# Multi-layer graph attention with feed-forward blocks and normalisation over batched graphs

A Trainium2 kernel in raw Bass, and a series of changes to it. Each change is traced through the code, then its result is given.

The kernel runs U = 3G units, one per layer and group of T = 4 graphs, as a software pipeline in which step s works on units s - 2 to s + 3. A first attention layer is spread over four stages, early to end, and its results go through DRAM scratch to the later layers. Five engine programs each run their own `body` through `steps`: 31 unrolled steps, a `Fori` loop over the middle, and an unrolled tail. The tensor engine accumulates in PSUM with high and low float32r halves, ACT does exponentials, Gelu and copies, Vector does statistics and low halves, Pool does scaling and masks, and the sync queue moves data. Only explicit semaphores order the engines, with most thresholds computed by `st.nth` and `st.nth0`.

## The inputs

The reference program's inputs, by name, type and shape:

~~~text
x: float32 [128, 128, 256]
adj: int32 [128, 128, 128]
L0_gnn_W_fc: float32 [32, 256]
L0_gnn_W_attn: float32 [1, 64]
L1_gnn_attn_w: float32 [3, 512]
L1_gnn_attn_b: float32 [3]
L1_gnn_W1: float32 [3, 256, 1024]
L1_gnn_b1: float32 [3, 1024]
L1_gnn_W2: float32 [3, 1024, 256]
L1_gnn_b2: float32 [3, 256]
L1_gnn_g1: float32 [3, 256]
L1_gnn_beta1: float32 [3, 256]
L1_gnn_g2: float32 [3, 256]
L1_gnn_beta2: float32 [3, 256]
~~~

## The kernel

This version passes the check below. Parts that the changes do not touch are left out, as marked.

~~~python
from contextlib import ExitStack
import concourse.bass as bass
from concourse import mybir
ALU = mybir.AluOpType
ACT = mybir.ActivationFunctionType
AX = mybir.AxisListType.X
F32 = mybir.dt.float32
F32R = mybir.dt.float32r
BF16 = mybir.dt.bfloat16
I32 = mybir.dt.int32
P = 128
T = 4
EPS = 1e-5
SLOPE = 0.2
BIG = 2.0 ** 100
class Step:
    def __init__(self, s, off=0, off0=0):
        self.s, self.off, self.off0 = s, off, off0
    def nth(self, unit, per=1, j=None):
        return unit * per + (per if j is None else j) + self.off * per
    def nth0(self, group, per=1, j=None):
        return group * per + (per if j is None else j) + self.off0 * per
def build(nc, x, adj, w_fc, w_attn0, attn_w, attn_b, w1, b1, w2, b2, g1, beta1, g2, beta2, out):
    B, N, D = x.shape
    L = w1.shape[0]
    F = w1.shape[2]
    O = w_fc.shape[0]
    K1 = D // P
    C = F // P
    G = B // T
    CH = 8
    PER = L * CH
    FILL = 7
    U = L * G
    assert N == P and K1 == 2 and C == 8 and L == 3 and G % CH == 0
    def layer(n):
        return n % PER // CH
    def group(n):
        return n // PER * CH + n % CH
# ... lines 40 to 42 left out
    xs_u = nc.dram_tensor("x_scratch", (L * G, P, T, D), F32, kind="Internal").ap()
    r_u = nc.dram_tensor("r_scratch", (G, P, T, D), F32, kind="Internal").ap()
    m_u = nc.dram_tensor("m_scratch", (G, P, T, P // 2), I32, kind="Internal").ap()
    ctx = ExitStack()
    with ctx:
        def sb(name, shape, dt=F32):
            return ctx.enter_context(nc.sbuf_tensor(name, shape, dt))
        def sem(name):
            return ctx.enter_context(nc.semaphore(name))
# ... lines 52 to 65 left out
        a_col = sb("a_col", [O, 2])
        v_row = sb("v_row", [P, 2, D])
        ident = sb("ident", [P, P])
        ident_b = sb("ident_b", [P, P], BF16)
        eye_i = sb("eye_i", [P, P], I32)
        neg_half = sb("neg_half", [P, T])
        spare = sb("spare", [P, 2])
        xb = [sb(f"xb{i}", [P, T, D]) for i in range(2)]
        hb = [sb(f"hb{i}", [P, T, D]) for i in range(2)]
        zt_hi = sb("zt_hi", [P, K1, T * P], F32R)
        zt_lo = sb("zt_lo", [P, K1, T * P], F32R)
        g_hi = sb("g_hi", [P, C, T * P], F32R)
        g_lo = sb("g_lo", [P, C, T * P], F32R)
# ... lines 79 to 124 left out
        HC = C // 2
        raw1 = [xb, [ub, vb]]
        raw2 = [hb, [xo, elu_r]]
        bank = [ctx.enter_context(nc.psum_tensor(f"bank{i}", [P, 512], F32)) for i in range(4)]
        ps_y = bank[2:4]
        turn = [0, 1, 2, 3, 0, 2, 1, 3]
        ps_s = ctx.enter_context(nc.psum_tensor("ps_s", [P, T * P], F32))
        ps_s0 = ctx.enter_context(nc.psum_tensor("ps_s0", [P, T * P], F32))
        ps_u = [ctx.enter_context(nc.psum_tensor(f"ps_u{i}", [P, 512], F32)) for i in range(2)]
# ... lines 134 to 218 left out
        def live(u):
            return 0 <= u < U
        def early_step(v):
            return v - FILL if v < CH else 2 + L * (v - CH)
        stage_of = {early_step(v) + j: {} for v in range(G) for j in range(4)}
        for v in range(G):
            for j in range(4):
                stage_of[early_step(v) + j][j] = v
        def early(s):
            return stage_of.get(s, {}).get(0)
        def middle(s):
            return stage_of.get(s, {}).get(1)
        def late(s):
            return stage_of.get(s, {}).get(2)
        def end(s):
            return stage_of.get(s, {}).get(3)
        def residual_x(v):
            return xin[1] if v < CH else xin[0]
        def made(v):
            return xin[1] if v < CH else h0[v % 2]
        POOL_LOW = (2, 5)
        def low_done(eng, st, s, c):
            own = [b for b in range(c + 1) if b in POOL_LOW]
            eng.wait_ge(g_lo_ready, st.nth(s, C - len(POOL_LOW), c + 1 - len(own)))
            if own:
                eng.wait_ge(g_lo_pool, st.nth(s, len(POOL_LOW), len(own)))
        def pick(units, st, u):
            if isinstance(st.off, int):
                return units[u]
            return units[bass.ds(st.off0 + u, 1)].rearrange("o n t d -> (o n) t d")
        def steps(eng, body, rest, s_rest):
            for s in range(-FILL, PER):
                if s == s_rest:
                    rest()
                body(Step(s))
            n = G // CH - 2
            with eng.Fori(0, n) as i:
                i = nc.s_assert_within(i, 0, n - 1, skip_runtime_bounds_check_because="the loop ends before n")
                for s in range(PER, 2 * PER):
                    body(Step(s, i * PER, i * CH))
            for s in range(U - PER, U + 2):
                body(Step(s))
        block = ctx.enter_context(nc.Block())
        @block.sync
        def _(sp):
            def spread(v):
                return v.partition_broadcast(P)
# ... lines 266 to 274 left out
            def raw_weights(l):
                if l >= 2:
                    sp.wait_ge(w_hi_ready, 2 * K1 * (l - 1))
                    sp.wait_ge(w_ready, 2 * K1 * (l - 1))
                    sp.wait_ge(b1_ps, l - 1)
                for k in range(K1):
                    sp.dma_start(raw1[l % 2][k].rearrange("p t d -> p (t d)"),
                                 w1[l, k * P:(k + 1) * P, :]).then_inc(w_in[l], 16)
                    sp.dma_start(raw2[l % 2][k][:, :, :], w2[l].rearrange("(c p) d -> p c d", p=P)[
                        :, k * HC:(k + 1) * HC, :]).then_inc(w_in[l], 16)
            def rest():
                raw_weights(2)
                sp.wait_ge(w_ready, 2 * K1 * 2)
                sp.wait_ge(w_hi_ready, 2 * K1 * 2)
                sp.dma_start(xo[:, 0:L, :], spread(b2)).then_inc(rows_in, 16)
                sp.dma_start(bb_row[:, :, :], spread(beta1)).then_inc(rows_in, 16)
                sp.dma_start(aw_row[:, :, :], spread(attn_w)).then_inc(rows_in, 16)
                sp.dma_start(ab_col[:, :], spread(attn_b)).then_inc(rows_in, 16)
                sp.dma_start(g1_row[:, :, :], spread(g1)).then_inc(rows_in, 16)
                sp.dma_start(g2_row[:, :, :], spread(g2)).then_inc(rows_in, 16)
                sp.dma_start(beta2_row[:, :, :], spread(beta2)).then_inc(rows_in, 16)
            raw_weights(0)
            raw_weights(1)
            def body(st):
                s = st.s
                v0, v1, v2, v3 = early(s), middle(s), late(s), end(s)
                if v0 is not None:
                    if v0 > CH:
                        sp.wait_ge(x1_ready, st.nth0(v0 - 1))
                    elif v0:
                        sp.wait_ge(h0_ready, st.nth0(v0 - 1))
                    sp.dma_start(xin[0][:, :, :], pick(x_u, st, v0)).then_inc(xin_in, 16)
                if s == -3:
                    sp.wait_ge(w_hi_ready, 2 * K1 * L)
                    sp.wait_ge(w_ready, 2 * K1 * L)
                    sp.wait_ge(b1_ps, L)
                if live(s + 3):
                    if live(s + 2):
                        sp.wait_ge(scores_ready, st.nth(s + 2))
                    sp.dma_start(m1[(s + 3) % 2][:, :, :].bitcast(I32), pick(m_u, st, group(s + 3))).then_inc(m_in, 16)
                    if layer(s + 3) == 0 and (group(s + 3) < CH or group(s + 3) == G - 1):
                        sp.wait_ge(h_out, 16 * st.nth0(group(s + 3)))
                    if live(s + 1):
                        sp.wait_ge(u_done, st.nth(s + 1))
                    sp.dma_start(xb[(s + 3) % 2][:, :, :],
                                 pick(xs_u, st, layer(s + 3) * G + group(s + 3))).then_inc(x_in, 16)
                if live(s - 2):
                    if s >= PER and live(s + 4) and layer(s + 4) == 0 and group(s + 4) % CH == CH - 1:
                        sp.wait_ge(h_out, 16 * st.nth0(group(s + 4)))
                    sp.wait_ge(xo_ready, st.nth(s - 2))
                    l, g = layer(s - 2), group(s - 2)
                    dst = pick(out_u, st, g) if l == L - 1 else pick(xs_u, st, (l + 1) * G + g)
                    sp.dma_start(dst, xo[:, :, :]).then_inc(y_out, 16)
                if live(s - 1) and layer(s - 1) == L - 1:
                    sp.dma_start(xin[1][:, :, :], pick(r_u, st, group(s - 1))).then_inc(r_in, 16)
                if v0 is not None:
                    if live(s):
                        sp.wait_ge(g_lo_pool, st.nth(s, 2))
                    if v0:
                        sp.wait_ge(masks0_ready, st.nth0(v0 - 1))
                        sp.wait_ge(masks_sum, st.nth0(v0 - 1))
                    sp.dma_start(adj_i[:, :, :], pick(adj_u, st, v0)).then_inc(adj_in, 16)
                if v3 is not None:
                    sp.wait_ge(r_out, 16 * st.nth0(v3))
                    sp.wait_ge(m_out, 16 * st.nth0(v3))
                    sp.wait_ge(x_made, st.nth0(v3))
                    sp.dma_start(pick(xs_u, st, v3), made(v3)[:, :, :]).then_inc(h_out, 16)
                if v2 is not None and v2 < CH:
                    if v2:
                        sp.wait_ge(h_out, 16 * st.nth0(v2 - 1))
                    sp.dma_start(xin[1][:, :, :], pick(x_u, st, v2)).then_inc(xr_in, 16)
                if v1 is not None:
                    sp.wait_ge(masks_ready, st.nth0(v1))
                    sp.dma_start(pick(m_u, st, v1), m_new[:, :, :].bitcast(I32)).then_inc(m_out, 16)
                if v2 is not None:
                    sp.wait_ge(x1_ready, st.nth0(v2))
                    sp.dma_start(pick(r_u, st, v2), elu_r[:, :, :]).then_inc(r_out, 16)
            steps(sp, body, rest, -FILL + 1)
            sp.wait_ge(y_out, 16 * U)
            sp.wait_ge(r_out, 16 * G)
            sp.wait_ge(h_out, 16 * G)
            sp.wait_ge(m_out, 16 * G)
        @block.tensor
        def _(pe):
# ... lines 359 to 363 left out
            def bias_shift(l):
                pe.wait_ge(w_in[l], 16 * 2 * K1)
                if l == 2:
                    pe.wait_ge(b1_ready, 1)
                for c in range(C):
                    for k in range(K1):
                        mm = pe.matmul(bank[0][:, l * C + c:l * C + c + 1],
                                       raw1[l % 2][k].rearrange("p t d -> p (t d)")[:, c * P:(c + 1) * P],
                                       beta1_col[:, l, k:k + 1], start=(k == 0), stop=(k == K1 - 1))
                mm.then_inc(b1_ps, 1)
            bias_shift(0)
            bias_shift(1)
            pe.wait_ge(ident_ready, 2)
            def score_rows(scores, mask, dot, done):
                for t in range(T):
                    pe.matmul(scores[:, t * P:(t + 1) * P], dot[:, 1, t:t + 1].to_broadcast((P, P)), ident[:, :],
                              is_transpose=True, start=(t == 0), stop=True, skip_group_check=True)
                pe.matmul(scores[:, :], ident_b[:, :], mask.rearrange("p t m -> p (t m)"),
                          start=False, stop=True, skip_group_check=True).then_inc(done, 1)
            def bank_read(st, s, c):
                if c in POOL_LOW:
                    pe.wait_ge(gelu_done, st.nth(s, C, c + 1))
                else:
                    pe.wait_ge(g_lo_ready, st.nth(s, C - 2, c + 1 - sum(b < c for b in POOL_LOW)))
            def turn_weights(dst, done):
                for t in range(T):
                    mm = pe.transpose(dst[:, t * P:(t + 1) * P], e1[:, t, :], ident[:, :])
                mm.then_inc(done, 1)
            def aggregate(weights, rows, done):
                for t in range(T):
                    pe.matmul(ps_u[t // 2][:, t % 2 * D:(t % 2 + 1) * D], weights[:, t, :], rows[:, t, :],
                              start=True, stop=True).then_inc(done, 1)
            def body(st):
                s = st.s
                v1, v2 = middle(s), late(s)
                l = layer(s)
                def hidden(c):
                    if not live(s):
                        return
                    if s == c == 0 and isinstance(st.off, int):
                        pe.wait_ge(w_hi_ready, 2 * K1 * L)
                        pe.wait_ge(w_ready, 2 * K1 * L)
                        pe.wait_ge(b1_ready, 2)
                    if c == 0:
                        pe.wait_ge(zt_hi_ready, st.nth(s))
                        pe.wait_ge(zt_lo_ready, st.nth(s))
                    if bank[turn[c]] in ps_y and c < 4 and live(s - 1):
                        pe.wait_ge(v_done, st.nth(s - 1, 2, turn[c] - 1))
                    if c >= 4:
                        bank_read(st, s, turn[:4].index(turn[c]))
                    n = 0
                    for k in range(K1):
                        for w, z in ((w1_hi, zt_hi), (w1_hi, zt_lo), (w1_lo, zt_hi)):
                            mm = pe.matmul(bank[turn[c]][:, :], w[:, l, k, c * P:(c + 1) * P], z[:, k, :],
                                           start=(n == 0), stop=(n == 3 * K1 - 1))
                            n += 1
                    mm.then_inc(ff1_done, 1)
                def second(r):
# ... lines 422 to 425 left out
                    for c in range(C):
                        if r == 0:
                            low_done(pe, st, s, c)
                        y = ps_y[r // 2][:, r % 2 * D:(r % 2 + 1) * D]
                        for n, (g, w) in enumerate(((g_hi, w2_hi), (g_hi, w2_lo), (g_lo, w2_hi))):
                            mm = pe.matmul(y, g[:, c, r * P:(r + 1) * P], w[:, l, c, :],
                                           start=(c == 0 and n == 0), stop=(c == C - 1 and n == 2))
                    mm.then_inc(ff2_done, 1)
                hidden(0)
                if live(s + 1):
                    pe.wait_ge(et_ready, st.nth(s + 1))
                    if late(s - 1) is not None:
                        pe.wait_ge(elu_parts, st.nth0(late(s - 1)))
                    if live(s):
                        pe.wait_ge(zt_lo_ready, st.nth(s))
                    aggregate(et, xb[(s + 1) % 2], agg_done)
                hidden(1)
                if live(s + 2):
                    pe.wait_ge(dots_ready, st.nth(s + 2, 2 * T))
                    pe.wait_ge(m_in, 16 * st.nth(s + 2))
                    if live(s + 1):
                        pe.wait_ge(et_ready, st.nth(s + 1))
                    score_rows(ps_s, m1[s % 2][:, :, :], dots[s % 2], scores_ready)
                if v2 is not None:
                    pe.wait_ge(e0_ready, st.nth0(v2))
                    turn_weights(ps_s0, et0_ps)
                hidden(2)
                hidden(3)
                if v1 is not None:
                    pe.wait_ge(dots0_ready, st.nth0(v1, 2 * T))
                    pe.wait_ge(masks0_ready, st.nth0(v1))
                    if v1:
                        pe.wait_ge(et0_ready, st.nth0(v1 - 1))
                    score_rows(ps_s0, m0[:, :, :], dots0, scores0_ready)
                for c in range(4, C):
                    hidden(c)
                if live(s + 1):
                    pe.wait_ge(z_ready, st.nth(s + 1))
                    for k in range(K1):
                        for t in range(T):
                            mm = pe.transpose(ps_u[k][:, t * P:(t + 1) * P], ub[:, t, k * P:(k + 1) * P], ident[:, :])
                    mm.then_inc(zt_ps, 1)
                second(0)
# ... lines 469 to 483 left out
        def _(act):
            def high_halves(l):
                act.wait_ge(w_in[l], 16 * 2 * K1)
                for k in range(K1):
                    act.activation(w1_hi[:, l, k, :], raw1[l % 2][k].rearrange("p t d -> p (t d)"), ACT.Copy,
                                   scale=g1_col[:, l, k:k + 1]).then_inc(w_hi_ready, 1)
                    act.activation(w2_hi[:, l, k * HC:(k + 1) * HC, :], raw2[l % 2][k][:, :, :],
                                   ACT.Copy).then_inc(w_hi_ready, 1)
            act.wait_ge(const_in, 16 * 5)
            high_halves(0)
            high_halves(1)
            act.wait_ge(w_ready, 2 * K1 * 2)
            act.wait_ge(b1_ready, 1)
            def exps(scores, cols):
                for t in range(T):
                    src = scores[:, t * P:(t + 1) * P]
                    act.activation(e1[:, t, :], src, ACT.Exp, bias=cols[:, 0, t:t + 1])
                    a = act.activation(e2[:, t, :], src, ACT.Exp, bias=cols[:, 1, t:t + 1], scale=SLOPE)
                return a
            def norm_relu(dst, src, rs, nm):
                for t in range(T):
                    a = act.activation(dst[:, t, :], src[:, t, :], ACT.Relu, bias=nm[:, t:t + 1], scale=rs[:, t:t + 1])
                return a
            def body(st):
                s = st.s
                v0, v1, v2, v3 = early(s), middle(s), late(s), end(s)
                def turned0():
                    if v2 is not None:
                        act.wait_ge(et0_ps, st.nth0(v2))
                        if v2:
                            act.wait_ge(agg0_done, st.nth0(v2 - 1, T))
                        act.activation(et0.rearrange("p t m -> p (t m)"), ps_s0[:, :], ACT.Copy).then_inc(et0_ready, 1)
                if live(s):
                    for c in range(C):
# ... lines 518 to 524 left out
                        else:
                            full = g_full
                            if c == POOL_LOW[0] and early(s - 1) is not None:
                                act.wait_ge(masks0_ready, st.nth0(early(s - 1)))
                                act.wait_ge(masks_sum, st.nth0(early(s - 1)))
                            elif c == POOL_LOW[1]:
                                act.wait_ge(g_lo_pool, st.nth(s, 2, 1))
                        act.activation(full, block_in, ACT.Gelu, bias=bias).then_inc(gelu_done, 1)
                        if c == 1:
                            turned0()
                else:
                    turned0()
                if live(s + 1):
                    act.wait_ge(zt_ps, st.nth(s + 1))
                    for k in range(K1):
                        a = act.activation(zt_hi[:, k, :], ps_u[k][:, :], ACT.Copy)
                    a.then_inc(zt_hi_ready, 1)
                if live(s + 2):
                    act.wait_ge(cc_ready, st.nth(s + 2))
                    exps(ps_s, cc).then_inc(e12_ready, 1)
                if v3 is not None:
                    act.wait_ge(nm3_ready, st.nth0(v3))
                    norm_relu(made(v3), elu_r, rs3, nm3).then_inc(x_made, 1)
                if v2 is not None:
                    act.wait_ge(rinv0_ready, st.nth0(v2))
                    if v2:
                        act.wait_ge(r_out, 16 * st.nth0(v2 - 1))
                        act.wait_ge(x_made, st.nth0(v2 - 1))
                    if live(s - 1):
# ... lines 554 to 561 left out
                if live(s + 2):
                    act.wait_ge(et_ps, st.nth(s + 2))
                    if live(s + 1):
                        act.wait_ge(agg_done, st.nth(s + 1, T))
                    act.activation(et.rearrange("p t m -> p (t m)"), ps_s[:, :], ACT.Copy).then_inc(et_ready, 1)
                if v0 is not None:
                    act.wait_ge(nm4_ready, st.nth0(v0))
                    if v0 >= 2:
                        act.wait_ge(agg0_done, st.nth0(v0 - 2, T))
                    if v0 >= CH + 2:
                        act.wait_ge(h_out, 16 * st.nth0(v0 - 2))
                    norm_relu(h0[v0 % 2], xin[0], rs4, nm4).then_inc(h0_ready, 1)
                if v1 is not None:
                    act.wait_ge(cc0_ready, st.nth0(v1))
                    if live(s + 2):
                        act.wait_ge(et_ps, st.nth(s + 2))
                    exps(ps_s0, cc0).then_inc(e12_0_ready, 1)
            steps(act, body, lambda: high_halves(2), -FILL + 2)
        @block.vector
        def _(dve):
            done = [0]
            def link(ins):
                done[0] += 1
                ins.then_inc(pro, 1)
                dve.wait_ge(pro, done[0])
# ... lines 587 to 590 left out
            def low_halves(l):
                dve.wait_ge(w_in[l], 16 * 2 * K1)
                for k in range(K1):
                    dve.wait_ge(w_hi_ready, 2 * (K1 * l + k) + 1)
                    dve.scalar_tensor_tensor(out=w1_lo[:, l, k, :], in0=raw1[l % 2][k].rearrange("p t d -> p (t d)"),
                                             scalar=g1_col[:, l, k:k + 1], in1=w1_hi[:, l, k, :].bitcast(F32),
                                             op0=ALU.mult, op1=ALU.subtract).then_inc(w_ready, 1)
                    dve.wait_ge(w_hi_ready, 2 * (K1 * l + k) + 2)
                    dve.tensor_tensor(w2_lo[:, l, k * HC:(k + 1) * HC, :], raw2[l % 2][k][:, :, :],
                                      w2_hi[:, l, k * HC:(k + 1) * HC, :].bitcast(F32),
                                      ALU.subtract).then_inc(w_ready, 1)
            def biases(l0, l1):
                dve.wait_ge(b1_ps, l1)
                dve.tensor_tensor(b1_eff[:, l0:l1, :].rearrange("p l c -> p (l c)"), bank[0][:, l0 * C:l1 * C],
                                  b1_col[:, l0:l1, :].rearrange("p l c -> p (l c)"), ALU.add).then_inc(b1_ready, 1)
            def rest():
                low_halves(2)
                biases(2, L)
                dve.wait_ge(rows_in, 16 * 7)
                link(dve.tensor_tensor(bb_row[:, :, :], bb_row[:, :, :], xo[:, 0:L, :], ALU.add))
            dve.wait_ge(ident_ready, 3)
            low_halves(0)
            low_halves(1)
            biases(0, 2)
            def branch_biases(nth, u, scores, sm, dot, cols, per_head, steps_sem, ready):
                dve.tensor_reduce(sm[:, 0, :], scores.rearrange("p (t m) -> p t m", t=T), AX, ALU.max)
                if per_head is None:
# ... lines 618 to 623 left out
                dve.scalar_tensor_tensor(out=sm[:, 3, :], in0=sm[:, 2, :], scalar=SLOPE, in1=sm[:, 2, :],
                                         op0=ALU.mult, op1=ALU.max).then_inc(steps_sem, 1)
                dve.wait_ge(steps_sem, nth(u, 3, 3))
                dve.tensor_tensor(cols[:, 0, :], sm[:, 1, :], sm[:, 3, :], ALU.subtract)
                dve.scalar_tensor_tensor(out=cols[:, 1, :], in0=sm[:, 1, :], scalar=SLOPE, in1=sm[:, 3, :],
                                         op0=ALU.mult, op1=ALU.subtract).then_inc(ready, 1)
            def weights(nth, u, rs, ri, e12, e_done, r_done):
                dve.wait_ge(e12, nth(u))
                for t in range(T):
                    ins = dve.scalar_tensor_tensor(out=e1[:, t, :], in0=e1[:, t, :], scalar=1.0, in1=e2[:, t, :],
                                                   op0=ALU.mult, op1=ALU.max, accum_out=rs[:, t:t + 1])
                ins.then_inc(e_done, 1)
                dve.wait_ge(e_done, nth(u))
                dve.reciprocal(ri[:, :], rs[:, :]).then_inc(r_done, 1)
            def row_dots(nth, u, dot, rows, vec, ready, graphs=range(T)):
                for t in graphs:
                    for j in range(2):
                        if t:
                            dve.wait_ge(ready, nth(u, 2 * T, 2 * t + j - 1))
                        dve.tensor_tensor_reduce(junk[:, j, :], rows[:, t, :], vec(j), 1.0, 0.0,
                                                 ALU.mult, ALU.add, dot[:, j, t:t + 1]).then_inc(ready, 1)
            def statistics(rows, st_t, ready):
                for t in range(T):
                    ins = dve.bn_stats(st_t[:, t, :], rows[:, t, :])
                ins.then_inc(ready, 1)
            def variance(nth, u, st_t, mv, ve, mv_ready, ve_ready):
                for t in range(T):
                    ins = dve.bn_aggr(mv[:, t, :], st_t[:, t, :])
                ins.then_inc(mv_ready, 1)
                dve.wait_ge(mv_ready, nth(u))
                dve.tensor_scalar(ve[:, :], mv[:, :, 1], EPS, None, ALU.add).then_inc(ve_ready, 1)
            def normalise(dst, rows, mv, rs, ready):
                for t in range(T):
                    ins = dve.tensor_scalar(dst[:, t, :], rows[:, t, :], mv[:, t, 0:1], rs[:, t:t + 1],
                                            ALU.subtract, ALU.mult)
                ins.then_inc(ready, 1)
            def body(st):
                s = st.s
                v0, v1, v2, v3 = early(s), middle(s), late(s), end(s)
                def g_low(c):
                    if live(s) and c not in POOL_LOW:
                        dve.wait_ge(gelu_done, st.nth(s, C, c + 1))
                        dve.tensor_tensor(g_lo[:, c, :], bank[turn[c]][:, :], g_hi[:, c, :].bitcast(F32),
                                          ALU.subtract).then_inc(g_lo_ready, 1)
                if live(s - 1):
                    dve.wait_ge(h_ready, st.nth(s - 1))
                    if live(s - 2):
                        dve.wait_ge(z2_ready, st.nth(s - 2))
                    if late(s - 1) is not None:
                        dve.wait_ge(x1_ready, st.nth0(late(s - 1)))
                    for r in range(2):
                        dve.wait_ge(ff2_done, st.nth(s - 1, T, 2 * r + 2))
# ... lines 676 to 678 left out
                if live(s + 1):
# ... lines 680 to 685 left out
                    if early(s - 1) is not None:
                        dve.wait_ge(dots0_ready, st.nth0(early(s - 1), 2 * T))
                    for t in range(T):
                        if t % 2 == 0:
# ... lines 690 to 716 left out
                if live(s - 1):
                    variance(st.nth, s - 1, st2, mv2, ve2, mv2_ready, ve2_ready)
                g_low(7)
                if v3 is not None:
                    dve.wait_ge(rs3_ready, st.nth0(v3))
                    dve.scalar_tensor_tensor(out=nm3[:, :], in0=mv3[:, :, 0], scalar=-1.0, in1=rs3[:, :],
                                             op0=ALU.mult, op1=ALU.mult).then_inc(nm3_ready, 1)
                if live(s + 1):
                    dve.wait_ge(zt_hi_ready, st.nth(s + 1))
                    for k in range(K1):
                        ins = dve.tensor_tensor(zt_lo[:, k, :], ps_u[k][:, :], zt_hi[:, k, :].bitcast(F32),
                                                ALU.subtract)
                    ins.then_inc(zt_lo_ready, 1)
                if v0 is not None:
                    dve.wait_ge(xin_in, 16 * st.nth0(v0))
                    statistics(xin[0], st4, st4_ready)
                    dve.wait_ge(st4_ready, st.nth0(v0))
                if live(s - 1):
                    dve.wait_ge(rs2_ready, st.nth(s - 1))
                    if live(s - 2):
                        dve.wait_ge(y_out, 16 * st.nth(s - 2))
                    normalise(xo, vb, mv2, rs2, z2_ready)
                if v0 is not None:
                    variance(st.nth0, v0, st4, mv4, ve4, mv4_ready, ve4_ready)
                if live(s + 2):
                    weights(st.nth, s + 2, rsum, rinv, e12_ready, e_ready, rinv_ready)
                if v1 is not None:
                    dve.wait_ge(scores0_ready, st.nth0(v1))
                    branch_biases(st.nth0, v1, ps_s0, small0, dots0, cc0, None, max0_steps, cc0_ready)
                if live(s + 3):
                    dve.wait_ge(x_in, 16 * st.nth(s + 3))
                    if live(s + 1):
                        dve.wait_ge(h_scaled, st.nth(s + 1))
                        dve.wait_ge(zt_ps, st.nth(s + 1))
                    l3 = layer(s + 3)
                    row_dots(st.nth, s + 3, dots[(s + 3) % 2], xb[(s + 3) % 2],
                             lambda j: aw_row[:, l3, j * D:(j + 1) * D], dots_ready, range(T // 2))
                if v0 is not None:
                    dve.wait_ge(rs4_ready, st.nth0(v0))
                    dve.scalar_tensor_tensor(out=nm4[:, :], in0=mv4[:, :, 0], scalar=-1.0, in1=rs4[:, :],
                                             op0=ALU.mult, op1=ALU.mult).then_inc(nm4_ready, 1)
                if live(s + 3):
                    row_dots(st.nth, s + 3, dots[(s + 3) % 2], xb[(s + 3) % 2],
                             lambda j: aw_row[:, l3, j * D:(j + 1) * D], dots_ready, range(T // 2, T))
                if v2 is not None:
                    dve.wait_ge(elu_parts, st.nth0(v2))
                    dve.scalar_tensor_tensor(out=elu_e.rearrange("p t d -> p (t d)"),
# ... lines 764 to 767 left out
                    if v2 < CH:
                        dve.wait_ge(xr_in, 16 * st.nth0(v2))
                    dve.scalar_tensor_tensor(out=elu_r.rearrange("p t d -> p (t d)"),
                                             in0=elu_e.rearrange("p t d -> p (t d)"), scalar=-1.0,
                                             in1=residual_x(v2).rearrange("p t d -> p (t d)"),
                                             op0=ALU.add, op1=ALU.add).then_inc(x1_ready, 1)
                    dve.wait_ge(x1_ready, st.nth0(v2))
                    statistics(elu_r, st3, st3_ready)
                    dve.wait_ge(st3_ready, st.nth0(v2))
                    dve.tensor_copy(small0[:, 4, :], neg_half[:, :])
                    variance(st.nth0, v2, st3, mv3, ve3, mv3_ready, ve3_ready)
                if v1 is not None:
                    weights(st.nth0, v1, rsum0, rinv0, e12_0_ready, e0_ready, rinv0_ready)
                if v0 is not None:
                    dve.wait_ge(h0_ready, st.nth0(v0))
                    if live(s + 3):
                        dve.wait_ge(dots_ready, st.nth(s + 3, 2 * T))
                    row_dots(st.nth0, v0, dots0, h0[v0 % 2], lambda j: v_row[:, j, :], dots0_ready)
                    dve.wait_ge(adj_in, 16 * st.nth0(v0))
                    if v0:
                        dve.wait_ge(m_out, 16 * st.nth0(v0 - 1))
                    dve.tensor_tensor(m_new[:, :, :], adj_i[:, :, :], eye_i[:, :].unsqueeze(1).to_broadcast((P, T, P)),
                                      ALU.add).then_inc(masks_sum, 1)
            steps(dve, body, rest, -FILL + 2)
        @block.gpsimd
        def _(pool):
# ... lines 794 to 796 left out
            for m in (ident, ident_b):
                pool.affine_select(out=m[:, :], in_=m[:, :], compare_op=ALU.not_equal, fill=1.0, base=0,
                                   pattern=[[-1, P]], channel_multiplier=1).then_inc(ident_ready, 1)
            pool.wait_ge(ident_ready, 2)
            pool.tensor_copy(eye_i[:, :], ident[:, :]).then_inc(ident_ready, 1)
            pool.wait_ge(ident_ready, 3)
            def all_graphs(row):
                return row.unsqueeze(1).to_broadcast((P, T, D))
            def take_waits(j):
                pool.tensor_tensor(spare[:, j:j + 1], neg_half[:, 0:1], neg_half[:, 0:1], ALU.mult)
            def inverse_root(value, ve, rs, ve_ready, rs_ready):
                pool.wait_ge(ve_ready, value)
                pool.tensor_tensor(rs[:, :], ve[:, :], neg_half[:, :], ALU.pow).then_inc(rs_ready, 1)
            def body(st):
                s = st.s
                v0, v1, v2 = early(s), middle(s), late(s)
                if live(s - 2):
                    l = layer(s - 2)
                    last = l == L - 1
                    pool.wait_ge(z2_ready, st.nth(s - 2))
                    pool.tensor_tensor(xo[:, :, :], xo[:, :, :], all_graphs(g2_row[:, l, :]),
                                       ALU.mult).then_inc(xo_scaled, 1)
                    pool.wait_ge(xo_scaled, st.nth(s - 2))
                    pool.tensor_tensor(xo[:, :, :], xo[:, :, :], all_graphs(beta2_row[:, l, :]),
                                       ALU.add).then_inc(xo_shifted if last else xo_ready, 1)
                    if last:
                        pool.wait_ge(xo_shifted, st.nth0(group(s - 2)))
                        pool.wait_ge(r_in, 16 * st.nth0(group(s - 2)))
                        pool.tensor_tensor(xo[:, :, :], xo[:, :, :], xin[1][:, :, :], ALU.add).then_inc(xo_ready, 1)
                if live(s + 1):
                    inverse_root(st.nth(s + 1), ve1, rs1, ve1_ready, rs1_ready)
                if live(s):
                    for c in POOL_LOW:
                        pool.wait_ge(gelu_done, st.nth(s, C, c + 1))
                        pool.tensor_tensor(g_lo[:, c, :], g_full, g_hi[:, c, :].bitcast(F32),
                                           ALU.subtract).then_inc(g_lo_pool, 1)
                if live(s + 1):
                    l = layer(s + 1)
                    pool.wait_ge(z_ready, st.nth(s + 1))
                    if live(s - 1):
                        pool.wait_ge(v_done, st.nth(s - 1, 2))
                    h = hb[(s + 1) % 2]
                    pool.tensor_tensor(h[:, :, :], ub[:, :, :], all_graphs(g1_row[:, l, :]), ALU.mult).then_inc(h_scaled, 1)
                if live(s - 1):
                    inverse_root(st.nth(s - 1), ve2, rs2, ve2_ready, rs2_ready)
                if live(s + 1):
                    pool.wait_ge(h_scaled, st.nth(s + 1))
                    pool.tensor_tensor(h[:, :, :], h[:, :, :], all_graphs(bb_row[:, l, :]), ALU.add).then_inc(h_ready, 1)
                if v0 is not None:
                    inverse_root(st.nth0(v0), ve4, rs4, ve4_ready, rs4_ready)
                if v1 is not None:
                    pool.wait_ge(masks_sum, st.nth0(v1))
                    take_waits(1)
                    pool.tensor_scalar(m_new[:, :, :], m_new[:, :, :], 0.0, -BIG,
                                       ALU.is_le, ALU.mult).then_inc(masks_ready, 1)
                if v0 is not None:
                    pool.wait_ge(adj_in, 16 * st.nth0(v0))
                    if v0:
                        pool.wait_ge(scores0_ready, st.nth0(v0 - 1))
                    take_waits(0)
                    pool.tensor_scalar(m0[:, :, :], adj_i[:, :, :], 0.0, -BIG,
                                       ALU.is_equal, ALU.mult).then_inc(masks0_ready, 1)
                if v2 is not None:
                    inverse_root(st.nth0(v2), ve3, rs3, ve3_ready, rs3_ready)
            steps(pool, body, lambda: None, -FILL + 1)
_INS = ["x", "adj", "L0_gnn_W_fc", "L0_gnn_W_attn", "L1_gnn_attn_w", "L1_gnn_attn_b", "L1_gnn_W1", "L1_gnn_b1",
        "L1_gnn_W2", "L1_gnn_b2", "L1_gnn_g1", "L1_gnn_beta1", "L1_gnn_g2", "L1_gnn_beta2"]
def kernel(**inputs):
# ... lines 865 to 870 left out
    for name in _INS:
        a = np.ascontiguousarray(inputs[name])
        arrays[f"in_{name}"] = a
        args.append(nc.dram_tensor(f"in_{name}", a.shape, mb.dt.from_np(a.dtype), kind="ExternalInput").ap())
    out = nc.dram_tensor("out", inputs["x"].shape, mb.dt.float32, kind="ExternalOutput").ap()
# ... lines 876 to 879 left out
~~~

## The check

Each version is built for the chip and then run in the instruction-level simulator with its race detector on. The run must end, and the outputs must be finite and agree with the reference within bounds. A version can fail by a data race (a PSUM bank conflict among them), a semaphore race, a deadlock, NaN or inf, wrong values, a read of memory that it has not written, or a refusal by the build. The simulator fills memory that was never written with NaN and refuses most reads of bytes that still belong to an earlier tile.

## Change 1, to the kernel above

~~~diff
--- before.py
+++ after.py
@@ -69,7 +69,7 @@
         ident_b = sb("ident_b", [P, P], BF16)
         eye_i = sb("eye_i", [P, P], I32)
         neg_half = sb("neg_half", [P, T])
-        spare = sb("spare", [P, 2])
+        spare = sb("spare", [P, 1])
         xb = [sb(f"xb{i}", [P, T, D]) for i in range(2)]
         hb = [sb(f"hb{i}", [P, T, D]) for i in range(2)]
         zt_hi = sb("zt_hi", [P, K1, T * P], F32R)
@@ -608,7 +608,6 @@
                 biases(2, L)
                 dve.wait_ge(rows_in, 16 * 7)
                 link(dve.tensor_tensor(bb_row[:, :, :], bb_row[:, :, :], xo[:, 0:L, :], ALU.add))
-            dve.wait_ge(ident_ready, 3)
             low_halves(0)
             low_halves(1)
             biases(0, 2)
@@ -784,6 +783,7 @@
                         dve.wait_ge(dots_ready, st.nth(s + 3, 2 * T))
                     row_dots(st.nth0, v0, dots0, h0[v0 % 2], lambda j: v_row[:, j, :], dots0_ready)
                     dve.wait_ge(adj_in, 16 * st.nth0(v0))
+                    dve.wait_ge(ident_ready, 3)
                     if v0:
                         dve.wait_ge(m_out, 16 * st.nth0(v0 - 1))
                     dve.tensor_tensor(m_new[:, :, :], adj_i[:, :, :], eye_i[:, :].unsqueeze(1).to_broadcast((P, T, P)),
@@ -802,8 +802,8 @@
             pool.wait_ge(ident_ready, 3)
             def all_graphs(row):
                 return row.unsqueeze(1).to_broadcast((P, T, D))
-            def take_waits(j):
-                pool.tensor_tensor(spare[:, j:j + 1], neg_half[:, 0:1], neg_half[:, 0:1], ALU.mult)
+            def take_waits():
+                pool.tensor_tensor(spare[:, :], neg_half[:, 0:1], neg_half[:, 0:1], ALU.mult)
             def inverse_root(value, ve, rs, ve_ready, rs_ready):
                 pool.wait_ge(ve_ready, value)
                 pool.tensor_tensor(rs[:, :], ve[:, :], neg_half[:, :], ALU.pow).then_inc(rs_ready, 1)
@@ -846,14 +846,14 @@
                     inverse_root(st.nth0(v0), ve4, rs4, ve4_ready, rs4_ready)
                 if v1 is not None:
                     pool.wait_ge(masks_sum, st.nth0(v1))
-                    take_waits(1)
+                    take_waits()
                     pool.tensor_scalar(m_new[:, :, :], m_new[:, :, :], 0.0, -BIG,
                                        ALU.is_le, ALU.mult).then_inc(masks_ready, 1)
                 if v0 is not None:
                     pool.wait_ge(adj_in, 16 * st.nth0(v0))
                     if v0:
                         pool.wait_ge(scores0_ready, st.nth0(v0 - 1))
-                    take_waits(0)
+                    take_waits()
                     pool.tensor_scalar(m0[:, :, :], adj_i[:, :, :], 0.0, -BIG,
                                        ALU.is_equal, ALU.mult).then_inc(masks0_ready, 1)
                 if v2 is not None:
~~~

The change narrows `spare` to one column that both `take_waits` calls write, and moves the Vector engine's `ident_ready` wait from its prologue to just before the sum into `m_new`. Two things are to be checked: whether every Vector read of `eye_i` and `neg_half` is still ordered after the writes of them, and whether successive Pool writes of the single `spare` column are ordered.

Pool raises `ident_ready` three times, the last in `pool.tensor_copy(eye_i[:, :], ident[:, :])`. The Vector sum into `m_new` reads `eye_i` below the moved `dve.wait_ge(ident_ready, 3)`. The copy of `neg_half` into `small0` first runs at step -5; `neg_half` is written by Vector itself, in its prologue through `link`, which waits on `pro` right behind the write. Both reads are ordered.

Pool writes `spare` at step -7 for v0 = 0 and again at step -6 for v1 = 0. In between it waits for `ve4_ready` at 2 and `masks_sum` at 1. Both come from Vector behind `h0_ready` at 1, which ACT raises behind `nm4_ready`, hence behind `rs4_ready` at 1. That signal belongs to `inverse_root`, the Pool instruction directly before the first `spare` write. The instruction after that write raises `masks0_ready`, which reaches Pool through `scores0_ready`, a wait placed below the second write.

The two writes race. Only the detector's rule is broken: both store `neg_half[:, 0:1]` times itself, so a chip's bytes would not differ.

Verdict: it fails with a data race.

Result: the version failed with a data race.

~~~text
RaceCondition: Single-core race (core 0)
WRITE(spare) without proper synchronization with prior op WRITE(spare) which is Pool instruction #12, but this WRITE is only synchronized with Pool instructions through #11.
Prior Instruction I-31605 :  PL TensorTensor wait:S[adj_in]>=16 out=[dt.float32@spare_set:[[1, 128], [1, 1]]] in=[dt.float32@neg_half_set:[[4, 128], [1, 1]], dt.float32@neg_half_set:[[4, 128], [1, 1]]] op=AluOpType.mult 
Current Instruction I-31610 :  PL TensorTensor wait:S[masks_sum]>=1 out=[dt.float32@spare_set:[[1, 128], [1, 1]]] in=[dt.float32@neg_half_set:[[4, 128], [1, 1]], dt.float32@neg_half_set:[[4, 128], [1, 1]]] op=AluOpType.mult 
~~~

## Change 2, to the kernel above

~~~diff
--- before.py
+++ after.py
@@ -69,7 +69,7 @@
         ident_b = sb("ident_b", [P, P], BF16)
         eye_i = sb("eye_i", [P, P], I32)
         neg_half = sb("neg_half", [P, T])
-        spare = sb("spare", [P, 2])
+        spare = sb("spare", [P, 1])
         xb = [sb(f"xb{i}", [P, T, D]) for i in range(2)]
         hb = [sb(f"hb{i}", [P, T, D]) for i in range(2)]
         zt_hi = sb("zt_hi", [P, K1, T * P], F32R)
@@ -784,6 +784,7 @@
                         dve.wait_ge(dots_ready, st.nth(s + 3, 2 * T))
                     row_dots(st.nth0, v0, dots0, h0[v0 % 2], lambda j: v_row[:, j, :], dots0_ready)
                     dve.wait_ge(adj_in, 16 * st.nth0(v0))
+                    dve.wait_ge(ident_ready, 3)
                     if v0:
                         dve.wait_ge(m_out, 16 * st.nth0(v0 - 1))
                     dve.tensor_tensor(m_new[:, :, :], adj_i[:, :, :], eye_i[:, :].unsqueeze(1).to_broadcast((P, T, P)),
@@ -802,8 +803,8 @@
             pool.wait_ge(ident_ready, 3)
             def all_graphs(row):
                 return row.unsqueeze(1).to_broadcast((P, T, D))
-            def take_waits(j):
-                pool.tensor_tensor(spare[:, j:j + 1], neg_half[:, 0:1], neg_half[:, 0:1], ALU.mult)
+            def take_waits():
+                pool.tensor_tensor(spare[:, :], neg_half[:, 0:1], neg_half[:, 0:1], ALU.mult)
             def inverse_root(value, ve, rs, ve_ready, rs_ready):
                 pool.wait_ge(ve_ready, value)
                 pool.tensor_tensor(rs[:, :], ve[:, :], neg_half[:, :], ALU.pow).then_inc(rs_ready, 1)
@@ -846,14 +847,14 @@
                     inverse_root(st.nth0(v0), ve4, rs4, ve4_ready, rs4_ready)
                 if v1 is not None:
                     pool.wait_ge(masks_sum, st.nth0(v1))
-                    take_waits(1)
+                    take_waits()
                     pool.tensor_scalar(m_new[:, :, :], m_new[:, :, :], 0.0, -BIG,
                                        ALU.is_le, ALU.mult).then_inc(masks_ready, 1)
                 if v0 is not None:
                     pool.wait_ge(adj_in, 16 * st.nth0(v0))
                     if v0:
                         pool.wait_ge(scores0_ready, st.nth0(v0 - 1))
-                    take_waits(0)
+                    take_waits()
                     pool.tensor_scalar(m0[:, :, :], adj_i[:, :, :], 0.0, -BIG,
                                        ALU.is_equal, ALU.mult).then_inc(masks0_ready, 1)
                 if v2 is not None:
~~~

The change narrows `spare` to one column that both `take_waits` calls write, and adds a second Vector wait on `ident_ready` before the sum into `m_new`, keeping the one in the prologue. Two things are to be checked: whether successive Pool writes of the single `spare` column are ordered, and whether `ident_ready` stays at 3 or above whenever the added wait runs, inside the loop included.

At step -7 Pool runs, for v0 = 0, `inverse_root` on `ve4`, then `take_waits()`, then the `tensor_scalar` that raises `masks0_ready`. At step -6, v1 = 0, and `take_waits()` writes `spare[:, :]` again, behind `ve4_ready` at 2 and `masks_sum` at 1. Vector raises `masks_sum` after `h0_ready` at 1, which follows `nm4_ready`, which follows `rs4_ready`: the increment of `inverse_root`, one Pool instruction before the first `spare` write. The `ve4_ready` path runs through the second `xin_in` load, held for that `h0_ready`, so it proves nothing newer. `scores0_ready`, which depends on `masks0_ready`, is waited for below the second write. The two writes race. Both store the same product, so the detector's rule is broken and a chip would not be harmed.

`ident_ready` gets one increment from each of two `affine_select` calls and one from the `tensor_copy` into `eye_i`. The added threshold is a constant 3 without `st.off`, and the prologue wait has already seen 3, so it passes on every trip.

Verdict: it fails with a data race.

Result: the version failed with a data race.

~~~text
RaceCondition: Single-core race (core 0)
WRITE(spare) without proper synchronization with prior op WRITE(spare) which is Pool instruction #12, but this WRITE is only synchronized with Pool instructions through #11.
Prior Instruction I-31606 :  PL TensorTensor wait:S[adj_in]>=16 out=[dt.float32@spare_set:[[1, 128], [1, 1]]] in=[dt.float32@neg_half_set:[[4, 128], [1, 1]], dt.float32@neg_half_set:[[4, 128], [1, 1]]] op=AluOpType.mult 
Current Instruction I-31611 :  PL TensorTensor wait:S[masks_sum]>=1 out=[dt.float32@spare_set:[[1, 128], [1, 1]]] in=[dt.float32@neg_half_set:[[4, 128], [1, 1]], dt.float32@neg_half_set:[[4, 128], [1, 1]]] op=AluOpType.mult 
~~~

## Change 3, to the kernel above

~~~diff
--- before.py
+++ after.py
@@ -232,10 +232,13 @@
             return stage_of.get(s, {}).get(2)
         def end(s):
             return stage_of.get(s, {}).get(3)
+        XO_IDLE = 5
+        def ahead(v):
+            return v > CH
         def residual_x(v):
             return xin[1] if v < CH else xin[0]
         def made(v):
-            return xin[1] if v < CH else h0[v % 2]
+            return xo if v < XO_IDLE else xin[1] if v < CH else h0[v % 2]
         POOL_LOW = (2, 5)
         def low_done(eng, st, s, c):
             own = [b for b in range(c + 1) if b in POOL_LOW]
@@ -298,12 +301,17 @@
             def body(st):
                 s = st.s
                 v0, v1, v2, v3 = early(s), middle(s), late(s), end(s)
-                if v0 is not None:
-                    if v0 > CH:
-                        sp.wait_ge(x1_ready, st.nth0(v0 - 1))
-                    elif v0:
+                if v3 is not None and v3 < CH:
+                    sp.wait_ge(x1_ready, st.nth0(v3))
+                    sp.dma_start(pick(r_u, st, v3), elu_r[:, :, :]).then_inc(r_out, 16)
+                if v0 is not None and not ahead(v0):
+                    if v0:
                         sp.wait_ge(h0_ready, st.nth0(v0 - 1))
                     sp.dma_start(xin[0][:, :, :], pick(x_u, st, v0)).then_inc(xin_in, 16)
+                if v2 is not None and v2 <= XO_IDLE:
+                    if v2:
+                        sp.wait_ge(x1_ready, st.nth0(v2 - 1))
+                    sp.dma_start(xin[1][:, :, :], pick(x_u, st, v2)).then_inc(xr_in, 16)
                 if s == -3:
                     sp.wait_ge(w_hi_ready, 2 * K1 * L)
                     sp.wait_ge(w_ready, 2 * K1 * L)
@@ -339,16 +347,18 @@
                     sp.wait_ge(m_out, 16 * st.nth0(v3))
                     sp.wait_ge(x_made, st.nth0(v3))
                     sp.dma_start(pick(xs_u, st, v3), made(v3)[:, :, :]).then_inc(h_out, 16)
-                if v2 is not None and v2 < CH:
-                    if v2:
-                        sp.wait_ge(h_out, 16 * st.nth0(v2 - 1))
+                if v2 is not None and XO_IDLE < v2 < CH:
+                    sp.wait_ge(h_out, 16 * st.nth0(v2 - 1))
                     sp.dma_start(xin[1][:, :, :], pick(x_u, st, v2)).then_inc(xr_in, 16)
                 if v1 is not None:
                     sp.wait_ge(masks_ready, st.nth0(v1))
                     sp.dma_start(pick(m_u, st, v1), m_new[:, :, :].bitcast(I32)).then_inc(m_out, 16)
-                if v2 is not None:
+                if v2 is not None and v2 >= CH:
                     sp.wait_ge(x1_ready, st.nth0(v2))
                     sp.dma_start(pick(r_u, st, v2), elu_r[:, :, :]).then_inc(r_out, 16)
+                v = early(s + 1)
+                if v is not None and ahead(v):
+                    sp.dma_start(xin[0][:, :, :], pick(x_u, st, v)).then_inc(xin_in, 16)
             steps(sp, body, rest, -FILL + 1)
             sp.wait_ge(y_out, 16 * U)
             sp.wait_ge(r_out, 16 * G)
@@ -405,7 +415,7 @@
                         pe.wait_ge(w_ready, 2 * K1 * L)
                         pe.wait_ge(b1_ready, 2)
                     if c == 0:
-                        pe.wait_ge(zt_hi_ready, st.nth(s))
+                        pe.wait_ge(zt_hi_ready, st.nth(s, K1))
                         pe.wait_ge(zt_lo_ready, st.nth(s))
                     if bank[turn[c]] in ps_y and c < 4 and live(s - 1):
                         pe.wait_ge(v_done, st.nth(s - 1, 2, turn[c] - 1))
@@ -537,8 +547,7 @@
                 if live(s + 1):
                     act.wait_ge(zt_ps, st.nth(s + 1))
                     for k in range(K1):
-                        a = act.activation(zt_hi[:, k, :], ps_u[k][:, :], ACT.Copy)
-                    a.then_inc(zt_hi_ready, 1)
+                        act.activation(zt_hi[:, k, :], ps_u[k][:, :], ACT.Copy).then_inc(zt_hi_ready, 1)
                 if live(s + 2):
                     act.wait_ge(cc_ready, st.nth(s + 2))
                     exps(ps_s, cc).then_inc(e12_ready, 1)
@@ -665,6 +674,16 @@
                         dve.wait_ge(gelu_done, st.nth(s, C, c + 1))
                         dve.tensor_tensor(g_lo[:, c, :], bank[turn[c]][:, :], g_hi[:, c, :].bitcast(F32),
                                           ALU.subtract).then_inc(g_lo_ready, 1)
+                def input_statistics():
+                    dve.wait_ge(xin_in, 16 * st.nth0(v0))
+                    statistics(xin[0], st4, st4_ready)
+                    dve.wait_ge(st4_ready, st.nth0(v0))
+                def input_variance():
+                    variance(st.nth0, v0, st4, mv4, ve4, mv4_ready, ve4_ready)
+                def input_shift():
+                    dve.wait_ge(rs4_ready, st.nth0(v0))
+                    dve.scalar_tensor_tensor(out=nm4[:, :], in0=mv4[:, :, 0], scalar=-1.0, in1=rs4[:, :],
+                                             op0=ALU.mult, op1=ALU.mult).then_inc(nm4_ready, 1)
                 if live(s - 1):
                     dve.wait_ge(h_ready, st.nth(s - 1))
                     if live(s - 2):
@@ -721,16 +740,16 @@
                     dve.wait_ge(rs3_ready, st.nth0(v3))
                     dve.scalar_tensor_tensor(out=nm3[:, :], in0=mv3[:, :, 0], scalar=-1.0, in1=rs3[:, :],
                                              op0=ALU.mult, op1=ALU.mult).then_inc(nm3_ready, 1)
-                if live(s + 1):
-                    dve.wait_ge(zt_hi_ready, st.nth(s + 1))
+                if v0 is not None:
+                    input_statistics()
+                if live(s + 1):
                     for k in range(K1):
+                        dve.wait_ge(zt_hi_ready, st.nth(s + 1, K1, k + 1))
                         ins = dve.tensor_tensor(zt_lo[:, k, :], ps_u[k][:, :], zt_hi[:, k, :].bitcast(F32),
                                                 ALU.subtract)
                     ins.then_inc(zt_lo_ready, 1)
                 if v0 is not None:
-                    dve.wait_ge(xin_in, 16 * st.nth0(v0))
-                    statistics(xin[0], st4, st4_ready)
-                    dve.wait_ge(st4_ready, st.nth0(v0))
+                    input_variance()
                 if live(s - 1):
                     dve.wait_ge(rs2_ready, st.nth(s - 1))
                     if live(s - 2):
~~~

The change stages early `made` rows in `xo`, reorders sync-queue loads and stores, counts `zt_hi_ready` per half, and adds Vector helpers for the input statistics and variance. Two things are to be checked: whether `mv4_ready` and `ve4_ready` rise exactly once per unit, as `st.nth0(v0)` assumes, and whether each `h_out` store from `xo` finishes before `norm_relu` or `normalise` next writes `xo`.

`variance` raises `mv4_ready` and `ve4_ready` once per call. The diff adds `input_variance()`, which calls it, while the call `variance(st.nth0, v0, st4, mv4, ve4, mv4_ready, ve4_ready)` below `normalise` still stands: two increments per unit. At step -7, v0 = 0 and neither unit s - 1 nor s + 1 is live, so both calls run back to back. The first ends with the `tensor_scalar` that reads `mv4`; the second opens with `bn_aggr` writing `mv4`, with no wait on `ve4_ready` between. That write races with the read. The doubled counts also meet the thresholds of later units too soon (2 for v0 = 1 at step -6), a second fault.

For `xo`, SP stores row v (0 to 4) at step v - 4, then issues `m_out` of v + 2. Vector waits for `m_out` at 16(v + 3) in that step, before `nm3_ready` of v + 1 and before `normalise` at step 1. By the Trainium skill ("DMA: Bandwidth & Descriptors"), each engine's increment lands after its earlier writes, and 128 partitions use all 16 engines. Those stores are ordered.

Verdict: it fails with a data race.

Result: the version failed with a data race.

~~~text
RaceCondition: Single-core race (core 0)
WRITE(mv4) without proper synchronization with prior op READ(mv4) which is DVE instruction #20, but this WRITE is only synchronized with DVE instructions through #19.
Prior Instruction I-21543 : DVE TensorScalarPtr wait:S[mv4_ready]>=1 out=[dt.float32@ve4_set:[[4, 128], [1, 4]]] in=[dt.float32@mv4_set+1:[[8, 128], [2, 4]], 0.00001] op0=AluOpType.add reverse0=False op1=AluOpType.bypass reverse1=False apply_transpose=False is_tensor_scalar_addr=False is_scalar_tensor_tensor=False is_tensor_tensor_scan=False negate_second_output=False  update:S[ve4_ready]++1
Current Instruction I-21544 : DVE BNStatsAggregate out=[dt.float32@mv4_set:[[8, 128], [1, 2]]] in=[dt.float32@st4_set:[[24, 128], [1, 6]]] 
~~~

## Change 4, to the kernel above

~~~diff
--- before.py
+++ after.py
@@ -400,10 +400,6 @@
                 def hidden(c):
                     if not live(s):
                         return
-                    if s == c == 0 and isinstance(st.off, int):
-                        pe.wait_ge(w_hi_ready, 2 * K1 * L)
-                        pe.wait_ge(w_ready, 2 * K1 * L)
-                        pe.wait_ge(b1_ready, 2)
                     if c == 0:
                         pe.wait_ge(zt_hi_ready, st.nth(s))
                         pe.wait_ge(zt_lo_ready, st.nth(s))
@@ -431,6 +427,9 @@
                             mm = pe.matmul(y, g[:, c, r * P:(r + 1) * P], w[:, l, c, :],
                                            start=(c == 0 and n == 0), stop=(c == C - 1 and n == 2))
                     mm.then_inc(ff2_done, 1)
+                if v2 is not None:
+                    pe.wait_ge(e0_ready, st.nth0(v2))
+                    turn_weights(ps_s0, et0_ps)
                 hidden(0)
                 if live(s + 1):
                     pe.wait_ge(et_ready, st.nth(s + 1))
@@ -446,18 +445,13 @@
                     if live(s + 1):
                         pe.wait_ge(et_ready, st.nth(s + 1))
                     score_rows(ps_s, m1[s % 2][:, :, :], dots[s % 2], scores_ready)
-                if v2 is not None:
-                    pe.wait_ge(e0_ready, st.nth0(v2))
-                    turn_weights(ps_s0, et0_ps)
-                hidden(2)
-                hidden(3)
                 if v1 is not None:
                     pe.wait_ge(dots0_ready, st.nth0(v1, 2 * T))
                     pe.wait_ge(masks0_ready, st.nth0(v1))
                     if v1:
                         pe.wait_ge(et0_ready, st.nth0(v1 - 1))
                     score_rows(ps_s0, m0[:, :, :], dots0, scores0_ready)
-                for c in range(4, C):
+                for c in range(2, C):
                     hidden(c)
                 if live(s + 1):
                     pe.wait_ge(z_ready, st.nth(s + 1))
~~~

The change drops the tensor engine's weight and bias waits before the first `hidden(0)`, and moves `turn_weights` ahead of `hidden(0)` and the `ps_s0` `score_rows` ahead of `hidden(2)`. Two things are to be checked: whether the remaining waits order the first matmuls after the writes of `w1_hi` and `w1_lo`, and whether the `et0_ready` wait can be met before `hidden(2)` is issued.

`hidden(0)` first reads weights at step 0. At step -2 the tensor engine passes `pe.wait_ge(m_in, 16 * st.nth(s + 2))` for unit 0, a threshold of 16. The sync queue issues that load at step -3, below waits for `w_hi_ready` and `w_ready` at `2 * K1 * L` = 12. Twelve is the full count: `high_halves` and `low_halves` each give 4 increments for each of 3 layers. So `w1_hi` and `w1_lo` are complete before the first matmul. The dropped `b1_ready` wait guarded the read of `bank[0]` by `biases(2, L)` before Vector step -5; `zt_lo_ready` at 1 comes from that strict FIFO queue at step -1.

From step -5 to step 1, v1 - 1 equals v2 of the same step; from v1 = 8 it belongs to an earlier step. At step 0, v1 = 6 and v2 = 5: the wait asks for 6, which `turned0()` supplies. ACT calls it after Gelu blocks 0 and 1, fed by `hidden(0)` and `hidden(1)`, and it takes `et0_ps` from `turn_weights`. All three precede the wait in the tensor queue, so it is met without `hidden(2)`.

Verdict: it passes the check.

Result: the version passed the check.

## Change 5, to the kernel above

~~~diff
--- before.py
+++ after.py
@@ -537,8 +537,7 @@
                 if live(s + 1):
                     act.wait_ge(zt_ps, st.nth(s + 1))
                     for k in range(K1):
-                        a = act.activation(zt_hi[:, k, :], ps_u[k][:, :], ACT.Copy)
-                    a.then_inc(zt_hi_ready, 1)
+                        act.activation(zt_hi[:, k, :], ps_u[k][:, :], ACT.Copy).then_inc(zt_hi_ready, 1)
                 if live(s + 2):
                     act.wait_ge(cc_ready, st.nth(s + 2))
                     exps(ps_s, cc).then_inc(e12_ready, 1)
@@ -665,6 +664,16 @@
                         dve.wait_ge(gelu_done, st.nth(s, C, c + 1))
                         dve.tensor_tensor(g_lo[:, c, :], bank[turn[c]][:, :], g_hi[:, c, :].bitcast(F32),
                                           ALU.subtract).then_inc(g_lo_ready, 1)
+                def input_statistics():
+                    dve.wait_ge(xin_in, 16 * st.nth0(v0))
+                    statistics(xin[0], st4, st4_ready)
+                    dve.wait_ge(st4_ready, st.nth0(v0))
+                def input_variance():
+                    variance(st.nth0, v0, st4, mv4, ve4, mv4_ready, ve4_ready)
+                def input_shift():
+                    dve.wait_ge(rs4_ready, st.nth0(v0))
+                    dve.scalar_tensor_tensor(out=nm4[:, :], in0=mv4[:, :, 0], scalar=-1.0, in1=rs4[:, :],
+                                             op0=ALU.mult, op1=ALU.mult).then_inc(nm4_ready, 1)
                 if live(s - 1):
                     dve.wait_ge(h_ready, st.nth(s - 1))
                     if live(s - 2):
~~~

The change makes the scalar engine increment `zt_hi_ready` after each half of `zt_hi` rather than once per unit, and defines three Vector helpers for the input branch. Two things are to be checked: whether the Vector wait on `zt_hi_ready` before `zt_lo` is computed covers both halves of the unit, and whether the waits in `hidden(0)` cover both halves of `zt_hi` and `zt_lo`.

For unit u Vector waits once, above the loop over k, with `dve.wait_ge(zt_hi_ready, st.nth(s + 1))`: a threshold of u + 1. ACT now reaches 2u + 1 after half 0 and 2u + 2 after half 1. For unit 0, at step -1, Vector is released at 1. It works on `ps_u[0]`, then reads `ps_u[1]` while ACT's second activation, which reads `ps_u[1]`, is not ordered before it. `ps_u[1]` is 512 fp32 values per partition, one whole 2 KiB bank. The Trainium skill ("PSUM — Partial Sum Buffer") says two engines on one bank and quadrant collide, reads against reads included. The subtraction also takes `zt_hi[:, 1, :]` unordered, but as its second operand; `ps_u[1]` comes first.

In `hidden(0)`, `zt_lo_ready` rises once per unit, after half 1, and covers both halves of `zt_lo`. `zt_hi_ready` at 1 is reached with one half of unit 0 written, and `zt_lo_ready` adds nothing there, because Vector waited for one half only. That use comes at step 0, after the bank collision of step -1.

Verdict: it fails with a data race.

Result: the version failed with a data race.

~~~text
PsumBankConflict: PSUM bank conflict (core 0): DVE READ(ps_u1) and the earlier Activation READ(ps_u1) both use PSUM bank 7, partitions 0-31, and nothing orders them: the earlier instruction is Activation instruction #136 and engine DVE is only synchronized with Activation instructions through #135. Two engines may not access one 2048-byte PSUM bank within the same 32-partition quadrant at the same time, reads included and whether or not their bytes overlap (here partitions 0-127 on Activation and 0-127 on DVE): the bank is one single-ported RAM per partition and the hardware does not arbitrate. On trn2 the NEFF runs to completion and NRT reports TRAINIUM_NC_ERROR_TYPE_PSUM_COLLISION (NRT_EXEC_COMPLETED_WITH_ERR, code 1004), a colliding read can return corrupted data and a colliding Activation or DVE write is mostly dropped; measured for every pairing of a PE write, an Activation read or write and a DVE read or write in one block, clean across quadrants and across banks. Order the two with a semaphore wait, or put them on different banks. (neuron-cc's scheduler fences such pairs, in a pass concourse does not run; Tile serializes the accesses to each PSUM bank.)
[cut]
~~~
